# A change to a kernel

A Trainium2 kernel in Tile. Each change is traced through the code before it is run; then its result is given, and at the end why.

## The inputs

From the reference program:

~~~python
kernel_name = 'mk_xattn_seq_d4_seqx_r4_7b808c'
~~~

The reference program's inputs, by name, type and shape:

~~~text
x: float32 [8, 256, 512]
ctx_2048: float32 [8, 256, 512]
mask_1x1xSxS2_fc1: float32 [1, 1, 256, 256]
mask_Bx1xSxS2_ff1: float32 [8, 1, 256, 256]
L0_xattn_Wqkv0: float32 [3072, 256]
L0_xattn_Wqkv1: float32 [3072, 256]
L0_xattn_Winj0: float32 [3072, 256]
L0_xattn_Winj1: float32 [3072, 256]
L0_xattn_Wo: float32 [256, 1024]
L0_xattn_bo: float32 [256]
L0_xattn_r_w_bias: float32 [16, 64]
L1_xattn_ln1_w: float32 [512]
L1_xattn_ln1_b: float32 [512]
L1_xattn_ln2_w: float32 [512]
L1_xattn_ln2_b: float32 [512]
L1_xattn_maa_x: float32 [512]
L1_xattn_maa_w: float32 [512]
L1_xattn_maa_k: float32 [512]
L1_xattn_maa_v: float32 [512]
L1_xattn_maa_r: float32 [512]
L1_xattn_maa_g: float32 [512]
L1_xattn_maa_w1: float32 [512, 160]
L1_xattn_maa_w2: float32 [5, 32, 512]
L1_xattn_time_decay: float32 [512]
L1_xattn_decay_w1: float32 [512, 64]
L1_xattn_decay_w2: float32 [64, 512]
L1_xattn_faaaa: float32 [32, 16, 1]
L1_xattn_Wr: float32 [512, 512]
L1_xattn_Wk: float32 [512, 512]
L1_xattn_Wv: float32 [512, 512]
L1_xattn_Wg: float32 [512, 512]
L1_xattn_Wo: float32 [512, 512]
L1_xattn_gn_w: float32 [512]
L1_xattn_gn_b: float32 [512]
L1_xattn_fmaa_k: float32 [512]
L1_xattn_fmaa_r: float32 [512]
L1_xattn_fWk: float32 [512, 512]
L1_xattn_fWr: float32 [512, 512]
L1_xattn_fWv: float32 [512, 512]
L2_xattn_ln1_s: float32 [512]
L2_xattn_ln1_b: float32 [512]
L2_xattn_w_qkv: float32 [512, 1536]
L2_xattn_b_qkv: float32 [1536]
L2_xattn_w_ao: float32 [512, 512]
L2_xattn_b_ao: float32 [512]
L2_xattn_ln2_s: float32 [512]
L2_xattn_ln2_b: float32 [512]
L2_xattn_w_q: float32 [512, 512]
L2_xattn_b_q: float32 [512]
L2_xattn_w_kv: float32 [512, 1024]
L2_xattn_b_kv: float32 [1024]
L2_xattn_w_co: float32 [512, 512]
L2_xattn_b_co: float32 [512]
L2_xattn_ln3_s: float32 [512]
L2_xattn_ln3_b: float32 [512]
L2_xattn_w1: float32 [512, 2048]
L2_xattn_b1: float32 [2048]
L2_xattn_w2: float32 [2048, 512]
L2_xattn_b2: float32 [512]
L3_xattn_theta_w: float32 [128, 256]
L3_xattn_theta_b: float32 [128]
L3_xattn_phi_w: float32 [128, 256]
L3_xattn_phi_b: float32 [128]
L3_xattn_g_w: float32 [128, 256]
L3_xattn_g_b: float32 [128]
L3_xattn_w_w: float32 [256, 128]
L3_xattn_w_b: float32 [256]
L3_xattn_bn_gamma: float32 [256]
L3_xattn_bn_beta: float32 [256]
L3_xattn_bn_mean: float32 [256]
L3_xattn_bn_var: float32 [256]
~~~

## The kernel

This version passes the check below. Parts that the changes do not touch are left out, as marked.

~~~python
from contextlib import ExitStack
import numpy as np
import concourse.bass as bass
import concourse.tile as tile
from concourse import mybir
from concourse._compat import with_exitstack
from concourse.masks import make_identity
F32 = mybir.dt.float32
AF = mybir.ActivationFunctionType
ALU = mybir.AluOpType
AX = mybir.AxisListType
PSUM = bass.MemoryType.PSUM
P = 128
B, S, D = 8, 256, 512
ST = S // P
CT = D // P
# ... lines 17 to 50 left out
def ln_apply(g, xb, st_, xn):
    mv, rstd = st_
    for st in range(ST):
        g.nc.vector.tensor_scalar(
            xn[:, st, :], xb[:, st, :], mv[:, st, 0:1], rstd[:, st : st + 1],
            ALU.subtract, ALU.mult,
# ... lines 57 to 76 left out
class Filler:
    def __init__(self):
        self.at = {}
    def put(self, slot, fn):
        self.at.setdefault(slot, []).append(fn)
# ... lines 82 to 85 left out
        for at in sorted(k for k in self.at if k <= slot):
            self.run(at)
def stage_l0(g, pools):
    nc, tc, I = g.nc, g.tc, g.I
    X = {}
    DH, NP, L = 64, 8, D
    wp, wk, sm, ps = pools("l0w", 1), pools("l0", 2), pools("l0s", 4), g.psum("l0p")
# ... lines 93 to 99 left out
    def load_w(kind, b, i, ts=(0, 1), eng=nc.sync):
        for t in ts:
            shape = [P, 4, ST, P] if kind == "qk" else [P, 2, ST, 256]
            w = g.wpool.tile(shape, F32, tag="w", name="w" + kind)
            raw.setdefault((kind, b, i), []).append(w)
# ... lines 105 to 126 left out
    qs, ks, vs, vd, vrs, avs, pts = {}, {}, {}, {}, {}, {}, {}
    def qk_first(b, pr, t):
        zb, u = X[b], us[b]
        pp = ps.tile([P, L], F32, tag="mm", name="qkp", bufs=4)
        for ch in range(2):
            c = slice(ch * 256, ch * 256 + 256)
            for i, src in enumerate((zb, u)):
# ... lines 134 to 144 left out
    def act_sums(b):
# ... lines 146 to 158 left out
        def tile_(src, i):
            return lambda hf, k: src[:, k, hf * 256 + i * P : hf * 256 + (i + 1) * P]
        def sums(n):
            return lambda hf, k: t[n][:, k, hf, :]
        acts[b] = dict(enumerate(
# ... lines 164 to 169 left out
    def parts(kind, b, i):
        lo, hi = raw.pop((kind, b, i))
        if kind == "qk":
            a = [w.rearrange("p (h s) k o -> p s h (k o)", s=2)[:, s] for w in (lo, hi) for s in range(2)]
            return a, lambda t: [t.rearrange("p j (h l) -> p j h l", h=2)[:, j] for j in range(2)], (
                lambda w: lambda hf, k: w[:, hf, k * P : (k + 1) * P]
            )
        a = [w[:, s] for w in (lo, hi) for s in range(2)]
        return a, lambda t: [t.rearrange("p j (k l) -> p j k l", k=ST)[:, j] for j in range(2)], (
            lambda w: lambda hf, k: w[:, k, :]
        )
    def sums_tile(kind, b, i, n):
        pool, tag = ((g.wpool, "w"), (wk, "ws"))[n]
        t = pool.tile([P, 2, 512], F32, tag=tag, name="ws", bufs=(10, 3)[n])
        if first_use(kind, b, i):
            stores.append((kind, i, n, t))
            return t
        combos.setdefault((kind, b, i), []).append(t)
# ... lines 188 to 191 left out
    def load_sums(kind, b, i, n):
        t = sums_tile(kind, b, i, n)
        tc.keep_in_program_order(nc.sync.dma_start(out=t, in_=sd[kind, i][:, n]))
        if n:
            (a11, a12, _, a22), view, of = parts(kind, b, i)
            (s1, s2), (s3, s4) = map(view, combos[kind, b, i])
            combos[kind, b, i] = dict(enumerate(map(of, (a11, a12, s4, a22, s1, s2, s3)), 1))
    def weight_sums(kind, b, i):
        t = sums_tile(kind, b, i, 0)
        (a11, a12, a21, a22), view, of = parts(kind, b, i)
# ... lines 202 to 206 left out
    def weight_sums2(kind, b, i):
        view, of, (a11, a12, a21, a22, s1, s2) = combos.pop((kind, b, i))
# ... lines 209 to 212 left out
        combos[kind, b, i] = dict(enumerate(map(of, (a11, a12, s4, a22, s1, s2, s3)), 1))
    groups = {}
    def products(kind, b, i, *ns):
        bank = ps.tile([P, 2, 256], F32, tag="mm", name="gp", bufs=4)
        w, a = combos[kind, b, i], acts[b]
        for out, n in zip((bank[:, 0], bank[:, 1]), ns):
            for hf in range(2):
                for k in range(ST):
                    if kind == "qk":
                        nc.tensor.matmul(
                            out[:, hf * P : (hf + 1) * P], lhsT=w[n](hf, k), rhs=a[n](hf, k),
                            start=k == 0, stop=k == ST - 1,
                        )
                    elif hf == i % 2:
                        nc.tensor.matmul(out, lhsT=a[n](hf, k), rhs=w[n](hf, k), start=k == 0, stop=k == ST - 1)
# ... lines 228 to 258 left out
    def add(kind, i, out, x, y, biased, eng=nc.vector):
# ... lines 260 to 268 left out
    def scores(b, un, it):
        ic = slice(it * 64, (it + 1) * 64)
        sp = ps.tile([P, 2, L], F32, tag="s", name="sp", bufs=2)
# ... lines 272 to 280 left out
        maxs.append((sp, nmax, (b, un, it)))
    def exp():
        sp, nmax, of = maxs.pop(0)
# ... lines 284 to 291 left out
        exps.append((pe, ssum, of))
    maxs, exps, halves, probs = [], [], [], []
    def norm():
        pe, ssum, of = exps.pop(0)
        rinv = sm.tile([P, 2], F32, tag="rinv", name="rinv")
        nc.vector.reciprocal(rinv, ssum)
        nc.gpsimd.tensor_scalar(pe[:, 0, :], pe[:, 0, :], rinv[:, 0:1], 1.0, ALU.mult, ALU.mult)
        halves.append((pe, rinv, of))
    def norm2():
        pe, rinv, of = halves.pop(0)
        nc.scalar.mul(pe[:, 1, :], pe[:, 1, :], rinv[:, 1:2])
        probs.append((pe, of))
    def turn():
        pe, (b, un, it) = probs.pop(0)
        if it == 0:
            pts[b, un] = wk.tile([P, 8, 2, L], F32, tag="pt", name="pt", bufs=1)
        nc.vector.transpose(pts[b, un][:, it], pe)
# ... lines 309 to 325 left out
    def values(b, un):
        pt, vr = pts.pop((b, un)), vrs.pop((b, un))
        av = [ps.tile([P, 8, 32], F32, tag="mm", name="av", bufs=4) for _ in range(4)]
        for kb in range(16):
            for r in range(4):
                rows_ = slice(32 * r, 32 * r + 32)
                for h in range(2):
                    nc.tensor.matmul(
                        av[r][h * DH : (h + 1) * DH], lhsT=vr[rows_, kb, h * DH : (h + 1) * DH],
                        rhs=pt[rows_, :, h, 32 * kb : 32 * kb + 32], start=(kb == 0), stop=(kb == 15),
# ... lines 336 to 340 left out
    def load_wo(part):
        w = g.wpool.tile([P, 4, S], F32, tag="w", name="wo")
        wo.append(w)
# ... lines 344 to 347 left out
    def out_proj(b, n):
        part, mt, c, zb = n // 4, n % 4 // 2, slice(256 * (n % 2), 256 * (n % 2) + 256), X[b]
        op = ps.tile([P, 256], F32, tag="mm", name="op", bufs=4)
# ... lines 351 to 364 left out
    def norm_sum(b):
        zb = X[b]
        rows[b] = wk.tile([P, L], F32, tag="rs", name="zs", bufs=2)
        nc.gpsimd.tensor_tensor(rows[b], zb[:, 0, :], zb[:, 1, :], ALU.add)
    def norm_mean(b):
        zb = X[b]
        mp = ps.tile([P, L], F32, tag="mm", name="mp", bufs=4)
        nc.tensor.matmul(mp, lhsT=ones, rhs=rows.pop(b), start=True, stop=True)
        sq = [wk.tile([P, L], F32, tag="rs", name="sq", bufs=2) for _ in range(ST)]
        for k in range(ST):
            nc.vector.tensor_tensor(zb[:, k, :], zb[:, k, :], mp, ALU.subtract)
            nc.gpsimd.tensor_tensor(sq[k], zb[:, k, :], zb[:, k, :], ALU.mult)
        nc.gpsimd.tensor_tensor(sq[0], sq[0], sq[1], ALU.add)
        rows[b] = sq[0]
    def norm_var(b):
        zb = X[b]
        vp = ps.tile([P, L], F32, tag="mm", name="vp", bufs=4)
        nc.tensor.matmul(vp, lhsT=ones, rhs=rows.pop(b), start=True, stop=True)
        rs = wk.tile([P, L], F32, tag="rs", name="rs", bufs=2)
        nc.scalar.activation(rs, vp, AF.Ln, bias=g.eps)
        nc.scalar.activation(rs, rs, AF.Exp, scale=-0.5)
        rows[b] = rs
    def norm_scale(b, k):
        nc.gpsimd.tensor_tensor(X[b][:, k, :], X[b][:, k, :], rows[b], ALU.mult)
# ... lines 389 to 407 left out
    for b in range(B):
# ... lines 409 to 415 left out
        for i, at in enumerate((-8, -4, 0, 6)):
            put_group(s + at, "v", b, i)
        for i, at in enumerate((-10, -6, -2, 2, 4, 8, 10), 1):
# ... lines 419 to 421 left out
        for n, at in enumerate((12.1, 13.1, 14.1, 15.1, 20.6, 21.6, 22.6, 23.6)):
            fill.put(s + at, lambda b=b, n=n: out_proj(b, n))
        for part, at in enumerate((6.9, 15.4)):
# ... lines 425 to 435 left out
    fill.put(48.4, lambda: g.middle.early(sm, ps))
    for n, at in enumerate((114, 116, 117, 119, 119, 121, 123, 124, 125, 126, 127)):
        fill.put(1.5 * at + 0.9, lambda n=n: g.middle.fill.until(n - 30))
    every = [(b, un) for b in range(B) for un in range(NP // 2)]
# ... lines 440 to 443 left out
    for n in range(-1, len(every)):
# ... lines 445 to 450 left out
        if n >= 0:
            turn()
# ... lines 453 to 460 left out
        if nxt:
# ... lines 462 to 466 left out
            turn()
            turn()
        fill.until(t + 2.2)
        for step, its in ((2, (3,)), (3, (4, 5)), (4, (6,)), (5, (7,))):
# ... lines 471 to 473 left out
            for it in its if nxt else ():
                norm2()
                scores(*nxt, it)
                turn()
# ... lines 478 to 485 left out
MCONST = {
    "maa_w1": (CT, 160), "maa_w2p": (D,), "maa_w2g": (D,), "decay_w1": (CT, 64), "decay_w2": (D,),
    "s0": (B, CT, 2, 8),
    "bones": (P,), "bmean": (P,), "cmean": (P,),
    "esel": (4, P), "gsel": (4, 32),
# ... lines 491 to 496 left out
class Middle:
# ... lines 498 to 502 left out
    def load_consts(self):
        tc, g, cp = self.tc, self.g, self.cp
        nc, I = g.nc, g.I
        self.c, at = {}, 0
        tile_ = cp.tile([P, NMB], F32, tag="constb", name="mconstb")
        for name, shape in MCONST.items():
            if name == "s0":
# ... lines 510 to 527 left out
    def scale_consts(self):
        g = self.g
        nc = g.nc
        for ct in range(CT):
            nc.vector.tensor_scalar(
                self.c["bfa"][:, ct, :], self.c["bones"], g.pv("faaaa", ct), None, ALU.mult
            )
    def early(self, sm, ps):
        self.sm, self.ps, self.wk = sm, ps, None
        self.plan()
    def run(self, pools):
        self.wk, self.sm, psums = pools("tm", 2), pools("tms", 2), ExitStack()
        self.ps = psums.enter_context(self.tc.tile_pool(name="tmp", bufs=2, space=PSUM))
        return self.loop(psums)
    def plan(self):
        g, cp, wpool = self.g, self.cp, self.wpool
        nc, I = g.nc, g.I
        HS, NG = 16, 4
        w1, w2, w2g, d1, d2, s0, bones, bmean, cmean, esel, gsel, bfa = self.c.values()
        class sm:
            tile = staticmethod(lambda *a, **k: self.sm.tile(*a, **k))
        class ps:
            tile = staticmethod(lambda *a, **k: self.ps.tile(*a, **k))
        class wk:
            @staticmethod
            def tile(shape, dt, tag, name, **k):
                if self.wk is None:
                    return wpool.tile(shape, dt, tag="w", name=name)
                return self.wk.tile(shape, dt, tag=tag, name=name, **k)
        def xn(name):
            return wk.tile([P, CT, S], F32, tag="xn", bufs=6, name=name)
        def new(tag, bufs=2):
            return wk.tile([P, CT, S], F32, tag=tag, name=tag, bufs=bufs)
        bufs = [4]
        def mm(name):
            return ps.tile([P, 2, S], F32, tag="mm", name=name, bufs=bufs[0])
        def flat(bank):
            return bank.rearrange("p j s -> p (j s)")
        t_ = {}
# ... lines 567 to 577 left out
        def shift(b):
# ... lines 579 to 583 left out
            for ct in range(CT):
                nc.vector.scalar_tensor_tensor(
                    xf[:, ct, :], sx[:, ct, :], g.pv("maa_x", ct), xa[:, ct, :], ALU.mult, ALU.add
                )
        def lora(b):
            xf = t_.pop(("xxx", b))
            tp = mm("tp")
            for j, (lo, m) in enumerate(((0, P), (P, 32))):
# ... lines 592 to 600 left out
        def mixed(b, c2, *fs):
# ... lines 602 to 612 left out
            for (f, maa), mp in zip(fs, mps):
                for ct in (2 * c2, 2 * c2 + 1):
                    nc.vector.scalar_tensor_tensor(
                        t_[maa, b][:, ct, :], mp[:, ct % 2, :], g.pv(maa, ct), sx[:, ct, :],
                        ALU.add, ALU.mult,
# ... lines 618 to 632 left out
            for c2 in range(CT // 2):
                wp = mm("wp")
                for j in range(2):
                    ct = 2 * c2 + j
                    nc.tensor.matmul(
                        wp[:, j, :], lhsT=d2[:, ct * P : (ct + 1) * P], rhs=dt, start=True, stop=True
                    )
                for j in range(2):
                    ct = 2 * c2 + j
                    nc.scalar.activation(w[:, ct, :], wp[:, j, :], AF.Exp, bias=g.pv("time_decay", ct))
        def load(b, W):
            t_[W, b] = rows_of(g.weight(wpool, I["l1" + W + "T"], name=W))
        def proj(b, W, src, c2):
            pp = mm("proj")
            for j in range(2):
                o = (2 * c2 + j) * P
                for k in range(CT):
                    nc.tensor.matmul(
                        pp[:, j, :], lhsT=t_[W, b][k][:, o : o + P], rhs=src[:, k, :],
                        start=(k == 0), stop=(k == CT - 1),
                    )
            return pp
        def kvrg(b, nm, c2):
            if c2 == 0:
                t_[nm, b] = new(nm)
            d = t_[nm, b][:, 2 * c2 : 2 * c2 + 2, :]
            pp = proj(b, "W" + nm, t_["maa_" + nm, b], c2)
            if nm == "g":
                nc.scalar.activation(d, pp, AF.Tanh, scale=0.5)
                nc.vector.scalar_tensor_tensor(d, d, 1.0, pp, ALU.add, ALU.mult)
            else:
                nc.scalar.copy(d, pp)
        def bonus(b):
            rk = xn("rk")
            nc.gpsimd.tensor_tensor(rk, t_["r", b], t_["k", b], ALU.mult)
            hv = t_["hv", b] = new("hv", 1)
            for c2 in range(CT // 2):
                hp = mm("hp")
                for j in range(2):
                    ct = 2 * c2 + j
                    nc.tensor.matmul(hp[:, j, :], lhsT=bfa[:, ct, :], rhs=rk[:, ct, :], start=True, stop=True)
                c = slice(2 * c2, 2 * c2 + 2)
                nc.vector.tensor_tensor(hv[:, c, :], hp, t_["v", b][:, c, :], ALU.mult)
        def head_norm(b, c2):
            y = t_["y", b, c2]
            yc = mm("yc")
            nc.tensor.matmul(yc, lhsT=cmean, rhs=y, start=True, stop=True)
            sq = t_["sq", b] = wk.tile([P, 2, S], F32, tag="sq", name="sq")
            nc.scalar.activation(sq, yc, AF.Square)
            nc.scalar.copy(y, yc)
        def head_norm2(b, c2):
            sq = t_["sq", b]
            vp = mm("gvar")
            nc.tensor.matmul(vp, lhsT=bmean, rhs=sq, start=True, stop=True)
            nc.scalar.activation(sq, vp, AF.Ln, bias=g.eps)
            nc.scalar.activation(sq, sq, AF.Exp, scale=-0.5)
        def gated(b, c2):
            sq, y = t_["sq", b], t_["y", b, c2]
            nc.gpsimd.tensor_tensor(y, y, sq, ALU.mult)
            for j in range(2):
                ct = 2 * c2 + j
                nc.scalar.activation(
                    y[:, j, :], y[:, j, :], AF.Identity, bias=g.pv("gn_b", ct), scale=g.pv("gn_w", ct)
                )
        def gate(b, c2):
            c = slice(2 * c2, 2 * c2 + 2)
            g_ = t_["g", b]
            nc.vector.scalar_tensor_tensor(g_[:, c, :], g_[:, c, :], 0.5, t_["y", b, c2], ALU.mult, ALU.mult)
        def proj_s(b, W, src, st):
            pp = flat(mm("projs"))
            for k in range(CT):
                nc.tensor.matmul(
                    pp, lhsT=src[:, k, st * P : (st + 1) * P], rhs=t_[W, b][k],
                    start=(k == 0), stop=(k == CT - 1),
                )
            return pp
        def out_proj(b, st):
            xb = t_["xo", b]
            op = proj_s(b, "Wo", t_["g", b], st)
            nc.vector.tensor_tensor(xb[:, st, :], xb[:, st, :], op, ALU.add)
        vbs, rss, w4s, yps = {}, {}, {}, {}
        def spread(b, ct, hf):
            v_ = t_["v", b]
            vb = vbs[b, ct, hf] = ps.tile([P, NG, 2, S], F32, tag="vb", name="vb", bufs=1)
            for j in range(2):
                for n in range(NG):
                    r = slice(32 * n, 32 * n + 32)
                    nc.tensor.matmul(
                        vb[:, n, j, 1:S], lhsT=esel[r, 2 * hf + j, :], rhs=v_[r, ct, 0 : S - 1],
                        start=True, stop=True,
                    )
        def states(b, ct, hf):
            if hf == 0:
                w4 = w4s[b, ct] = wk.tile([P, 4, S], F32, tag="w4", name="w4")
                nc.scalar.memzero(w4[:, :, 0:1])
                nc.scalar.activation(
                    w4[:, :, 1:S], t_["w", b][:, ct : ct + 1, 0 : S - 1].to_broadcast([P, 4, S - 1]),
                    AF.Exp, scale=-1.0,
                )
            w4 = w4s[b, ct]
            kb = t_["k", b][:, ct : ct + 1, 0 : S - 1].to_broadcast([P, 4, S - 1])
            rb = t_["r", b][:, ct : ct + 1, :].to_broadcast([P, 4, S])
            vb = vbs.pop((b, ct, hf)).rearrange("p n j l -> p (n j) l")
            nc.vector.tensor_copy(vb[:, :, 0], s0[:, b, ct, hf])
            for n2 in range(2):
                h = vb[:, 4 * n2 : 4 * n2 + 4, 1:S]
                nc.vector.tensor_tensor(h, h, kb, ALU.mult)
            rss[b, ct, hf] = []
            for n2 in range(2):
                a = wk.tile([P, 4, S], F32, tag="a", name="a", bufs=6)
                nc.vector.tensor_tensor_scan(
                    a.rearrange("p n l -> p (n l)"), w4.rearrange("p n l -> p (n l)"),
                    vb[:, 4 * n2 : 4 * n2 + 4, :].rearrange("p n l -> p (n l)"), 0.0, ALU.mult, ALU.add,
                )
                rs = wk.tile([P, 4, S], F32, tag="a", name="rs", bufs=6)
                nc.gpsimd.tensor_tensor(rs, a, rb, ALU.mult)
                rss[b, ct, hf].append(rs)
        def gather(b, ct, hf):
            if hf == 0:
                yps[b, ct] = ps.tile([P, S], F32, tag="y", name="yp", bufs=1)
                if ct % 2 == 0:
                    t_["y", b, ct // 2] = wk.tile([P, 2, S], F32, tag="y", name="y", bufs=2)
            yp = yps[b, ct]
            rs2 = rss.pop((b, ct, hf))
            for j in range(2):
                for n in range(NG):
                    nc.tensor.matmul(
                        yp[32 * n : 32 * n + 32, :], lhsT=gsel[:, 2 * hf + j, :],
                        rhs=rs2[n // 2][:, 2 * (n % 2) + j, :],
                        start=(hf == 0 and j == 0), stop=(hf == 1 and j == 1),
                    )
            if hf == 1:
                nc.vector.tensor_tensor(
                    t_["y", b, ct // 2][:, ct % 2, :], yp, t_["hv", b][:, ct, :], ALU.add
                )
        def cm_norm(b):
            t_["st", b] = ln_stats(g, sm, t_["xo", b])
        def cm_normed(b):
            t_["cn", b] = ln_apply(g, t_["xo", b], t_.pop(("st", b)), wk.tile([P, ST, D], F32, tag="xn", bufs=6, name="cn"))
        def cm_norm_T(b):
            xs = t_["cs", b] = cp.tile([P, CT, S + 1], F32, tag="xs", name="cs", bufs=2)
            nc.scalar.copy(xs[:, :, 0:1], g.sh[:, 0, :, b : b + 1])
            transposed(g, mm, t_.pop(("cn", b)), "ln2_w", "ln2_b", xs, 1)
        def cm_mix(b):
            xs = t_.pop(("cs", b))
            xa = xs[:, :, 1 : S + 1]
            sx = new("csx", 1)
            nc.gpsimd.tensor_tensor(sx, xs[:, :, 0:S], xa, ALU.subtract)
            for nm in ("fmaa_k", "fmaa_r"):
                y = t_[nm, b] = xn(nm)
                for ct in range(CT):
                    nc.scalar.mul(y[:, ct, :], sx[:, ct, :], g.pv(nm, ct))
                nc.gpsimd.tensor_tensor(y, y, xa, ALU.add)
        def cm_k(b, c2):
            if c2 == 0:
                t_["kk", b] = new("kk", 1)
            d = t_["kk", b][:, 2 * c2 : 2 * c2 + 2, :]
            pp = proj(b, "fWk", t_["fmaa_k", b], c2)
            nc.scalar.activation(d, pp, AF.Relu)
            nc.scalar.activation(d, d, AF.Square, scale=0.5 ** 0.5)
        def cm_r(b, st):
            th = t_["th", b, st] = wk.tile([P, D], F32, tag="th", name="th")
            nc.scalar.activation(th, proj_s(b, "fWr", t_["fmaa_r", b], st), AF.Tanh, scale=0.5)
        def cm_v(b, st):
            th, xb = t_.pop(("th", b, st)), t_["xo", b]
            vp = proj_s(b, "fWv", t_["kk", b], st)
            nc.vector.scalar_tensor_tensor(th, th, 1.0, vp, ALU.add, ALU.mult)
            nc.gpsimd.tensor_tensor(xb[:, st, :], xb[:, st, :], th, ALU.add)
        def store(b):
            g.x2[b] = g.dram([P, ST, D], f"x2_{b}")
            nc.sync.dma_start(out=g.x2[b], in_=t_.pop(("xo", b)))
        HD, NH = 32, 4
        runs = [(pre, b) for pre in ("a_", "c_") for b in range(B)]
        pin = lambda ins: self.tc.keep_in_program_order(ins)
        def at_fetch(i):
            pre, b = runs[i]
            x = t_["axi", i] = wk.tile([P, ST, D], F32, tag="xi", name="axi", bufs=1)
            nc.sync.dma_start(out=x, in_={"a_": g.x2, "c_": g.x3, "m_": g.x4}[pre][b])
        def at_inputs(i):
            pre, b = runs[i]
            if pre == "a_":
                t_["mk", i], t_["mb", i] = t_["mask"]
                return
            enc = t_["src", i] = wk.tile([P, CT, S], F32, tag="kk", name="enc", bufs=1)
            nc.sync.dma_start(out=enc, in_=I["ctxT"][b].rearrange("(k p) s -> p k s", p=P))
            mk = t_["mk", i] = wk.tile([P, ST, S], F32, tag="th", name="mk")
            nc.sync.dma_start(out=mk, in_=I["mask_b"][b].rearrange("(t p) k -> p t k", p=P))
            mb = t_["mb", i] = wk.tile([P, ST, S], F32, tag="sq", name="mb")
            nc.gpsimd.tensor_scalar(mb, mk, 10000.0, -10000.0, ALU.mult, ALU.add)
        def at_norm(i):
            t_["ast", i] = ln_stats(g, sm, t_["axi", i])
        def at_normed(i):
            xn_ = wk.tile([P, ST, D], F32, tag="sx", name="axn", bufs=1)
            t_["axn", i] = ln_apply(g, t_.pop(("axi", i)), t_.pop(("ast", i)), xn_)
        def at_norm_T(i):
            pre, b = runs[i]
            ln = t_["ln", i] = cp.tile([P, CT, S], F32, tag="xs", name="ln", bufs=2)
            transposed(g, mm, t_.pop(("axn", i)), pre + "ln_s", pre + "ln_b", ln, 0)
            if pre == "a_":
                t_["src", i] = ln
        def at_q(i, c2):
            pre, b = runs[i]
            if c2 == 0:
                t_["aq", i] = wk.tile([P, CT, S], F32, tag="w", name="aq")
            pp = proj(0, pre + "wq", t_["ln", i], c2)
            for j in range(2):
                ct = 2 * c2 + j
                nc.vector.tensor_scalar(
                    t_["aq", i][:, ct, :], pp[:, j, :], g.pv(pre + "bq", ct), 1.0 / HD ** 0.5,
                    ALU.add, ALU.mult,
                )
        def at_k(i, c2):
            pre, b = runs[i]
            if c2 == 0:
                t_["ak", i] = wk.tile([P, CT, S], F32, tag="k", name="ak")
            pp = proj(0, pre + "wk", t_["src", i], c2)
            for j in range(2):
                ct = 2 * c2 + j
                nc.scalar.activation(
                    t_["ak", i][:, ct, :], pp[:, j, :], AF.Identity, bias=g.pv(pre + "bk", ct)
                )
        def at_v(i, st):
            pre, b = runs[i]
            if st == 0:
                t_["av", i] = wk.tile([P, ST, D], F32, tag="v", name="av")
            vp = proj_s(0, pre + "wv", t_["src", i], st)
            pin(nc.vector.tensor_tensor(t_["av", i][:, st, :], vp, g.rv[pre + "bv"], ALU.add))
        def at_residual(i):
            pre, b = runs[i]
            x = t_["axo", i] = new(("hv", "csx")[i % 2], 1).rearrange("p c s -> p (c s)").rearrange(
                "p (t d) -> p t d", t=ST
            )
            nc.sync.dma_start(out=x, in_=(g.x2 if pre == "a_" else g.x3)[b])
            for st in range(ST):
                nc.gpsimd.tensor_tensor(x[:, st, :], x[:, st, :], g.rv[pre + "bo"], ALU.add)
        def at_out(i, st):
            pre, b = runs[i]
            x = t_["axo", i]
            op = proj_s(0, pre + "wo", t_["cx", i], st)
            pin(nc.vector.tensor_tensor(x[:, st, :], x[:, st, :], op, ALU.add))
        def at_store(i):
            pre, b = runs[i]
            to = g.x3 if pre == "a_" else g.x4
            to[b] = g.dram([P, ST, D], f"x{pre}{b}")
            nc.sync.dma_start(out=to[b], in_=t_.pop(("axo", i)))
        def at_load(W, src, col):
            t_[W, 0] = rows_of(g.weight(wpool, I[src], col, W))
        def at_consts():
            late = cp.tile([P, NMB], F32, tag="constb", name="lconstb")
            mk, mb = (late[:, j * D : (j + 1) * D].rearrange("p (t s) -> p t s", t=ST) for j in range(2))
            nc.scalar.dma_start(out=mk, in_=I["mask_f"].rearrange("(t p) k -> p t k", p=P))
            nc.gpsimd.tensor_scalar(mb, mk, 10000.0, -10000.0, ALU.mult, ALU.add)
            t_["mask"] = mk, mb
            nc.scalar.dma_start(out=late[:, 2 * D : 4 * D], in_=I["rvec"][0 : 2 * D].partition_broadcast(P))
            g.rv["a_bv"], g.rv["a_bo"] = late[:, 2 * D : 3 * D], late[:, 3 * D : 4 * D]
        def at_consts2():
            late = cp.tile([P, NMC], F32, tag="constc", name="lconstc")
            nc.scalar.dma_start(out=late[:, 0 : NRV - 2 * D], in_=I["rvec"][2 * D :].partition_broadcast(P))
            for name, n in RVEC[2:]:
                c = RCOL[name] - 2 * D
                g.rv[name] = late[:, c : c + n]
        def scores(i, ct):
            sps = t_["sp", i, ct] = [mm("sp") for _ in range(NH)]
            for qt in range(ST):
                for h in range(NH):
                    r = slice(h * HD, (h + 1) * HD)
                    nc.tensor.matmul(
                        sps[h][:, qt, :], lhsT=t_["aq", i][r, ct, qt * P : (qt + 1) * P],
                        rhs=t_["ak", i][r, ct, :], start=True, stop=True,
                    )
        def masked(i, ct, h2):
            pe = t_["pe", i, ct, h2] = wk.tile([P, 2 * ST, S], F32, tag="a", name="pe", bufs=6)
            for h in range(2):
                pin(nc.vector.tensor_tensor(
                    pe[:, ST * h : ST * h + ST, :], t_["sp", i, ct][2 * h2 + h], t_["mk", i], ALU.mult
                ))
            pe4 = pe.rearrange("p (h t) s -> p h (t s)", h=2)
            b4 = t_["mb", i].rearrange("p t s -> p (t s)").unsqueeze(1).to_broadcast([P, 2, ST * S])
            pin(nc.gpsimd.tensor_tensor(pe4, pe4, b4, ALU.add))
        def exps(i, ct, h2):
            pe = t_["pe", i, ct, h2]
            nmax = sm.tile([P, 2 * ST], F32, tag="nmax", name="nmax", bufs=4)
            pin(nc.vector.tensor_reduce(nmax, pe, AX.X, ALU.max, negate=True))
            ssum = t_["ssum", i, ct, h2] = sm.tile([P, 2 * ST], F32, tag="ssum", name="ssum", bufs=4)
            for r in range(2 * ST):
                nc.scalar.activation(
                    pe[:, r, :], pe[:, r, :], AF.Exp, bias=nmax[:, r : r + 1],
                    accum_out=ssum[:, r : r + 1],
                )
        def divided(i, ct, h2):
            pe = t_["pe", i, ct, h2]
            rinv = sm.tile([P, 2 * ST], F32, tag="rinv", name="rinv", bufs=4)
            pin(nc.vector.reciprocal(rinv, t_.pop(("ssum", i, ct, h2))))
            for r in range(2 * ST):
                pin(nc.gpsimd.tensor_scalar(
                    pe[:, r, :], pe[:, r, :], rinv[:, r : r + 1], 1.0, ALU.mult, ALU.mult
                ))
        def transposes(i, ct):
            pe = t_.pop(("pe", i, ct, 0))
            pt = t_["pt", i, ct, 0] = wk.tile([P, 2, ST, S], F32, tag="r", name="pt")
            for h in range(2):
                tp = mm("tp")
                for kt in range(ST):
                    for qt in range(ST):
                        nc.tensor.transpose(
                            tp[:, kt, qt * P : (qt + 1) * P], pe[:, ST * h + qt, kt * P : (kt + 1) * P], g.ident
                        )
                nc.scalar.copy(pt[:, h], tp)
        def turn(i, ct):
            pe = t_.pop(("pe", i, ct, 1))
            dt = wk.tile([P, 4, S], F32, tag="xn", name="dt", bufs=6)
            pt = t_["pt", i, ct, 1] = wk.tile([P, 4, S], F32, tag="w4", name="pt")
            pin(nc.vector.transpose(
                dt.rearrange("p c (x q) -> p x c q", q=32), pe.rearrange("p x (k c q) -> p (x k) c q", k=ST, c=4)
            ))
            to = g.dram([4, 32, 4, S], f"pt{i}_{ct}")
            nc.sync.dma_start(out=to.rearrange("r k c f -> (r k) c f"), in_=dt)
            for c in range(4):
                nc.sync.dma_start(out=pt[32 * c : 32 * c + 32], in_=to[:, :, c].rearrange("r k f -> k r f"))
        def values(i, ct):
            pts = [t_.pop(("pt", i, ct, h2)) for h2 in range(2)]
            pts[1] = pts[1].rearrange("p r (h t k q) -> p h k t r q", h=2, t=ST, k=ST)
            if ct == 0:
                t_["cx", i] = wk.tile([P, CT, S], F32, tag="g", name="cx")
            cx = mm("cp")[:, 0, :]
            for kt in range(ST):
                for h in range(NH):
                    col = (NH * ct + h) * HD
                    nc.tensor.matmul(
                        cx[h * HD : (h + 1) * HD, :], lhsT=t_["av", i][:, kt, col : col + HD],
                        rhs=pts[h // 2][:, h % 2, kt], start=(kt == 0), stop=(kt == ST - 1),
                    )
            nc.scalar.copy(t_["cx", i][:, ct, :], cx)
        wk_, vr_, g_ = ((0, "maa_w"), (1, "maa_k")), ((2, "maa_v"), (3, "maa_r")), ((4, "maa_g"),)
        steps = [
            (-3.9, fetch, "xi", 1), (-1, norm), (-0.4, normed), (0.2, norm_T), (0.5, shift), (1.1, lora),
            (1.97, mixed, 0, *wk_), (2.97, mixed, 1, *wk_), (3.97, mixed, 0, *vr_), (4.97, mixed, 1, *vr_),
            (5.97, mixed, 0, *g_), (6.97, mixed, 1, *g_),
            (4.2, decay), (4.1, kvrg, "k", 0), (5.2, decay2), (5.1, kvrg, "k", 1),
            (5.5, kvrg, "v", 0), (6.1, kvrg, "v", 1), (6.3, kvrg, "r", 0), (7.1, kvrg, "r", 1),
            (8.5, kvrg, "g", 0), (10.3, kvrg, "g", 1), (10.7, bonus),
            (13.4, head_norm, 0), (14.3, head_norm2, 0), (14.9, gated, 0), (15.8, gate, 0),
            (15, fetch, "xo", 2), (17.2, head_norm, 1), (18.05, head_norm2, 1), (18.6, gated, 1), (19.1, gate, 1),
        ]
        after = [
            (19.5, out_proj, 0), (19.8, out_proj, 1),
            (21, cm_norm), (21.6, cm_normed), (21.9, cm_norm_T), (22, cm_mix),
            ((23.4, 25.4, 24.4), cm_k, 0), ((24.3, 25.6, 24.6), cm_k, 1),
            ((23.7, 28.4, 26.4), cm_r, 0), ((26.2, 28.6, 26.6), cm_r, 1),
            ((27.2, 30.4, 28.4), cm_v, 0), ((28.5, 30.6, 28.6), cm_v, 1), ((29.6, 31.6, 29.6), store),
        ]
        def when(b, at):
            if b == 0 and at in FIRST:
                return FIRST.index(at) - 30
            return 8 * (b - 1) + (at[max(0, b - B + 3)] if isinstance(at, tuple) else at)
        FIRST = [-3.9, -1, -0.4, 0.2, 0.5, 1.1, 1.97, 2.97, 3.97, 4.97, 5.97, 6.97]
        fill = self.fill = Filler()
        for b in range(B):
            for at, fn, *args in steps + after:
                fill.put(when(b, at), lambda b=b, fn=fn, args=args: fn(b, *args))
        A0 = 8 * B
        for i in range(len(runs)):
            for at, fn, *args in (
                (-7.1, at_fetch), (-5.95, at_inputs), (-6.6, at_norm), (-5.9, at_normed), (-5.3, at_norm_T),
                (-4.8, at_q, 0), (-3.8, at_q, 1), (-2.8, at_k, 0), (-2.3, at_k, 1), (-1.3, at_v, 0), (-0.8, at_v, 1),
                (3.9, at_residual), (5.2, at_out, 0), (5.6, at_out, 1), (6.3, at_store),
            ):
                fill.put(A0 + CT * i + at, lambda i=i, fn=fn, args=args: fn(i, *args))
        runs.append(("m_", 0))
        for at, fn in ((-6.1, at_fetch), (-5.6, at_norm), (-4.9, at_normed), (-4.3, at_norm_T)):
            fill.put(A0 + CT * (2 * B) + at, lambda fn=fn: fn(2 * B))
        fill.put(58, at_consts)
        fill.put(70, at_consts2)
        uses = [
            ("Wk", 4.1, 5.1), ("Wv", 5.5, 6.1), ("Wr", 6.3, 7.1), ("Wg", 8.5, 10.3), ("Wo", 19.5, 19.8),
            ("fWk", (23.4, 25.4, 24.4), (24.3, 25.6, 24.6)), ("fWr", (23.7, 28.4, 26.4), (26.2, 28.6, 26.6)),
            ("fWv", (27.2, 30.4, 28.4), (28.5, 30.6, 28.6)),
        ]
        spans = []
        for b in range(B):
            for W, lo, hi in uses:
                spans.append((when(b, lo), when(b, hi), lambda b=b, W=W: load(b, W)))
        for pre, i, q, kv, o in (("a_", 0, "w_qkv", "w_qkv", "w_ao"), ("c_", B, "w_q", "w_kv", "w_co")):
            c = D if q == kv else 0
            for W, lo, hi, src, col in (
                ("wq", -4.8, -3.8, q, 0), ("wk", -2.8, -2.3, kv, c), ("wv", -1.3, -0.8, kv, c + D), ("wo", 5.2, 5.6, o, 0)
            ):
                lo, hi = A0 + CT * i + lo, A0 + CT * (i + B - 1) + hi
                spans.append((lo, hi, lambda W=pre + W, src=src, col=col: at_load(W, src, col)))
        spans.sort(key=lambda x: x[0])
        free = [-9.0, -9.0, -2.9, -0.9, 2.3]
        for lo, hi, fn in spans:
            free.sort()
            at = free.pop(0)
            assert at < lo, (at, lo)
            fill.put(at + 0.01, fn)
            free.append(hi)
        def loop(psums):
            every = [(b, ct, hf) for b in range(B) for ct in range(CT) for hf in range(2)]
            bufs[0] = 3
            fill.until(-0.001)
            spread(*every[0])
            for n, at in enumerate(every):
                states(*at)
                fill.until(n + 0.95)
                if n:
                    gather(*every[n - 1])
                fill.until(n + 0.99)
                if n + 1 < len(every):
                    spread(*every[n + 1])
            gather(*every[-1])
            psums.close()
            self.ps = psums.enter_context(self.tc.tile_pool(name="atp", bufs=8, space=PSUM))
            bufs[0] = 8
            every = [(i, ct) for i in range(2 * B) for ct in range(CT)]
            for at in every[:2]:
                scores(*at)
                masked(*at, 0)
                masked(*at, 1)
            for h2 in range(2):
                exps(*every[0], h2)
                divided(*every[0], h2)
            fill.until(A0 + 0.5)
            for n, at in enumerate(every):
                one, two = every[n + 1 : n + 2], every[n + 2 : n + 3]
                for nxt in one:
                    exps(*nxt, 0)
                    exps(*nxt, 1)
                turn(*at)
                for nxt in two:
                    scores(*nxt)
                for h2 in range(2):
                    for nxt in two:
                        masked(*nxt, h2)
                    if h2 == 0:
                        transposes(*at)
                    for nxt in one:
                        divided(*nxt, h2)
                fill.until(A0 + n + 0.5)
                if n:
                    values(*every[n - 1])
                fill.until(A0 + n + 0.99)
            values(*every[-1])
            fill.until(999)
            psums.close()
            return t_["ln", 2 * B]
        self.loop = loop
def stage_mlp(g, wk, sm, ps, ln0, l3):
    load, phi_g, product, theta, y, output = l3
    nc, X = g.nc, g.X
    lns, acts, w1s, w2s, hs, groups, sums, t_ = {0: ln0}, {}, {}, {}, {}, {}, {}, {}
    def mm(name):
        return ps.tile([P, 2, S], F32, tag="mm", name=name, bufs=4)
    def norm(b):
        t_["st", b] = ln_stats(g, sm, X[b])
    def normed(b):
        xn = wk.tile([P, ST, D], F32, tag="xn", name="xn", bufs=1)
        t_["xn", b] = ln_apply(g, X[b], t_.pop(("st", b)), xn)
    def norm_T(b):
        lns[b] = wk.tile([P, CT, S], F32, tag="xs", name="ln")
        transposed(g, mm, t_.pop(("xn", b)), "m_ln_s", "m_ln_b", lns[b], 0)
    def bias(b):
        for st in range(ST):
            nc.gpsimd.tensor_tensor(X[b][:, st, :], X[b][:, st, :], g.rv["b2"], ALU.add)
    def right_sums(t, b11, b12, b21, b22):
        t1, t2, t3, t4 = t
        nc.gpsimd.tensor_tensor(t1, b12, b11, ALU.subtract)
        nc.vector.tensor_tensor(t2, b22, t1, ALU.subtract)
        nc.gpsimd.tensor_tensor(t3, b22, b12, ALU.subtract)
        nc.vector.tensor_tensor(t4, b21, t2, ALU.subtract)
        return dict(enumerate((b11, b21, b22, t4, t1, t2, t3), 1))
    def left_sums(t, a11, a12, a21, a22):
        s1, s2, s3, s4 = t
        nc.gpsimd.tensor_tensor(s1, a21, a22, ALU.add)
        nc.vector.tensor_tensor(s2, s1, a11, ALU.subtract)
        nc.gpsimd.tensor_tensor(s3, a11, a21, ALU.subtract)
        nc.vector.tensor_tensor(s4, a12, s2, ALU.subtract)
        return dict(enumerate((a11, a12, s4, a22, s1, s2, s3), 1))
    def tiles(shape, tag, bufs):
        return [wk.tile(shape, F32, tag=tag, name=f"{tag}{n}", bufs=bufs) for n in (1, 2, 3, 4)]
    def act_sums(b):
        ln, p = lns.pop(b), (slice(0, P), slice(P, S))
        acts[b] = right_sums(
            tiles([P, 2, P], "ts", 8), *(ln[:, 2 * k : 2 * k + 2, p[i]] for k in range(2) for i in range(2))
        )
    def w1_sums(b, q):
        c = slice(q % 2 * S, q % 2 * S + S)
        w1s[b, q] = left_sums(
            tiles([P, 2, S], "ws", 13),
            *(g.w[f"w1_{2 * half + q // 2}"][k][:, :, c] for half in range(2) for k in range(2)),
        )
    def w2_sums(b, q):
        lo, hi = (g.w[f"w2_{2 * half + q // 2}"][q % 2] for half in range(2))
        w2s[b, q] = right_sums(
            tiles([P, 2, S], "ws", 13), *(w[:, :, c * S : c * S + S] for w in (lo, hi) for c in range(2))
        )
    def first(b, q, *ns):
        bank, w, a = mm("proj"), w1s[b, q], acts[b]
        for i, n in enumerate(ns):
            for j in range(2):
                for k in range(2):
                    nc.tensor.matmul(
                        bank[:, i, j * P : (j + 1) * P], lhsT=w[n][:, k, j * P : (j + 1) * P], rhs=a[n][:, k, :],
                        start=k == 0, stop=k == 1,
                    )
        return bank.rearrange("p i (j s) -> p i j s", j=2)
    def part(name, shape, tag, bufs):
        return wk.tile(shape, F32, tag=tag, name=name, bufs=bufs)
    def combine(b1, b2, outs, shape, tag, bufs):
        s15 = part("s15", [P, 2, *shape], "s15", 1)
        nc.scalar.copy(s15, b1)
        nc.vector.tensor_tensor(outs[0], b2[:, 0], s15[:, 0], ALU.add)
# ... lines 1145 to 1165 left out
    def first_plain(b, q):
        c = q % 2 * S
        banks = [mm("proj") for _ in range(2)]
        for half, bank in enumerate(banks):
# ... lines 1170 to 1174 left out
    def inner(b, q, x_lo, x_hi, lo, hi):
        for half, (x, t) in enumerate(((x_lo, lo), (x_hi, hi))):
# ... lines 1177 to 1185 left out
    def second(b, q, *ns):
        if q == 0 and 1 in ns:
            sums[b] = [ps.tile([P, 2, S], F32, tag="s", name=f"mo{i}", bufs=4) for i in range(4)]
# ... lines 1189 to 1202 left out
    every = [(b, q) for b in range(B) for q in range(4)]
# ... lines 1204 to 1207 left out
    for n, (b, q) in enumerate(every):
        if n + 2 < len(every):
            w1_sums(*every[n + 2])
        if q == 0 and b + 1 < B:
            norm(b + 1)
        if q == 1:
            bias(b)
            if b + 1 < B:
# ... lines 1216 to 1223 left out
        if q == 2 and b + 1 < B:
# ... lines 1225 to 1237 left out
    for b in range(B):
        if b + 2 < B:
            load(b + 2)
        if b + 1 < B:
            phi_g(b + 1)
        y(b)
        if b + 1 < B:
# ... lines 1245 to 1247 left out
def stage_l3(g, cp, wk, sm, ps):
    nc, X, I, out = g.nc, g.X, g.I, g.out
# ... lines 1250 to 1253 left out
    nc.vector.tensor_tensor(sc, sc, g.pv2("bn_gamma"), ALU.mult)
    sh = cp.tile([P, ST], F32, name="bn_sh")
    nc.vector.tensor_tensor(sh, g.pv2("w_b"), g.pv2("bn_mean"), ALU.subtract)
    nc.vector.tensor_tensor(sh, sh, sc, ALU.mult)
    nc.vector.tensor_tensor(sh, sh, g.pv2("bn_beta"), ALU.add)
    t_ = {}
    def bank(name):
        return ps.tile([P, D], F32, tag="mm", name=name, bufs=4)
    def row(name):
        return wk.tile([P, D], F32, tag="ws", name=name, bufs=13)
# ... lines 1264 to 1267 left out
    def phi_g(b):
        u = t_.pop(("u", b))
        pg = t_["pg", b] = [row("pg").rearrange("p (j s) -> p j s", j=2) for _ in range(2)]
        for m2 in range(2):
# ... lines 1272 to 1279 left out
            nc.vector.tensor_tensor(
                pg[m2], pp,
                g.rv["pg_b"].unsqueeze(1).to_broadcast([P, 2, S]), ALU.add,
# ... lines 1283 to 1313 left out
def fused_layers(ctx: ExitStack, tc: tile.TileContext, I, out):
    nc = tc.nc
    g = Ctx()
    g.nc, g.tc, g.I, g.out = nc, tc, I, out
# ... lines 1318 to 1330 left out
    g.sh = gp.tile([P, 2, CT, B], F32, name="sh")
    nc.gpsimd.dma_start(out=g.sh, in_=I["sh"])
    stack = ExitStack()
    def pools(name, bufs):
        return stack.enter_context(tc.tile_pool(name=name, bufs=bufs))
    def psum(name):
        return stack.enter_context(tc.tile_pool(name=name, bufs=2, space=PSUM))
    g.psum = psum
    def weight(pool, src, col=0, name="w"):
        src, halves = src.rearrange("(k p) o -> p k o", p=P), []
        for i in (0, 2):
            halves.append(pool.tile([P, 2, D], F32, tag="w", name=name))
# ... lines 1343 to 1355 left out
    X = g.X = [xp.tile([P, ST, D], F32, name=f"X{b}") for b in range(B)]
    wk = ctx.enter_context(tc.tile_pool(name="wk", bufs=2))
    sm = ctx.enter_context(tc.tile_pool(name="sm", bufs=2))
    wpool2 = ctx.enter_context(tc.tile_pool(name="weights2", bufs=6))
    g.w = {}
    for n, (w, b) in enumerate(((1, 0), (1, 2), (2, 0), (2, 2), (1, 1), (1, 3), (2, 1), (2, 3))):
        src, col = (I["w1"], b * D) if w == 1 else (I["w2"][b * D : (b + 1) * D, :], 0)
        g.w[f"w{w}_{b}"] = weight(wpool if n < 5 else wpool2, src, col, f"w{w}_{b}")
    for b in range(B):
# ... lines 1365 to 1372 left out
    ps = ctx.enter_context(tc.tile_pool(name="ps", bufs=2, space=PSUM))
    with tc.manual_schedule(engines={mybir.EngineType.PE}):
        stage_mlp(g, wk, sm, ps, ln0, stage_l3(g, sm, wk, sm, ps))
def host_layout(i):
# ... lines 1377 to 1383 left out
    a = {
        "x": x, "ctx": c, "ctxT": np.ascontiguousarray(c.transpose(0, 2, 1)),
        "mask_f": np.asarray(i["mask_1x1xSxS2_fc1"]).reshape(S, S),
        "mask_b": np.asarray(i["mask_Bx1xSxS2_ff1"]).reshape(B, S, S),
# ... lines 1388 to 1392 left out
    for nm in ("Wr", "Wk", "Wv", "Wg", "Wo", "fWk", "fWr", "fWv"):
# ... lines 1394 to 1402 left out
    a["sh"] = np.ascontiguousarray(c[:, 0:2].reshape(B, 2, CT, P).transpose(3, 1, 2, 0))
    s0 = c[:, 2:18].reshape(B, CT, P, 4, 2, 2).transpose(2, 0, 1, 4, 3, 5)
    a["s0"] = s0.reshape(P, B, CT, 2, 8)
# ... lines 1406 to 1410 left out
    a["esel"] = np.stack([((t4 == t)[:, None] & (th[:, None] == hs[None, :])) for t in range(4)], 1).astype(f)
# ... lines 1412 to 1437 left out
def kernel(**inputs):
# ... lines 1439 to 1448 left out
    out = nc.dram_tensor("out_0_dram", (B, S, D), F32, kind="ExternalOutput").ap()
# ... lines 1450 to 1453 left out
~~~

## The check

Each version is built for the chip and then run in the instruction-level simulator with its race detector on. The run must end, and the outputs must be finite and agree with the reference within bounds. A version can fail by a data race, a semaphore race, a deadlock, NaN or inf, wrong values, a read of memory that it has not written, or a refusal by the build. The simulator fills memory that was never written with NaN and refuses most reads of bytes that still belong to an earlier tile. Tile gives a tile its slot at its first write; tiles of one tag take their slots in the order in which the code first writes them, while other ready work may be reordered; a deadlock over slots is found when the kernel is built.

## Change 1, to the kernel above

~~~diff
--- before.py
+++ after.py
@@ -713,12 +713,14 @@
         vbs, rss, w4s, yps = {}, {}, {}, {}
         def spread(b, ct, hf):
             v_ = t_["v", b]
-            vb = vbs[b, ct, hf] = ps.tile([P, NG, 2, S], F32, tag="vb", name="vb", bufs=1)
+            vbs[b, ct, hf] = []
             for j in range(2):
+                vb = ps.tile([P, NG, S], F32, tag="vb", name="vb", bufs=2)
+                vbs[b, ct, hf].append(vb)
                 for n in range(NG):
                     r = slice(32 * n, 32 * n + 32)
                     nc.tensor.matmul(
-                        vb[:, n, j, 1:S], lhsT=esel[r, 2 * hf + j, :], rhs=v_[r, ct, 0 : S - 1],
+                        vb[:, n, 1:S], lhsT=esel[r, 2 * hf + j, :], rhs=v_[r, ct, 0 : S - 1],
                         start=True, stop=True,
                     )
         def states(b, ct, hf):
@@ -730,21 +732,19 @@
                     AF.Exp, scale=-1.0,
                 )
             w4 = w4s[b, ct]
-            kb = t_["k", b][:, ct : ct + 1, 0 : S - 1].to_broadcast([P, 4, S - 1])
-            rb = t_["r", b][:, ct : ct + 1, :].to_broadcast([P, 4, S])
-            vb = vbs.pop((b, ct, hf)).rearrange("p n j l -> p (n j) l")
-            nc.vector.tensor_copy(vb[:, :, 0], s0[:, b, ct, hf])
-            for n2 in range(2):
-                h = vb[:, 4 * n2 : 4 * n2 + 4, 1:S]
-                nc.vector.tensor_tensor(h, h, kb, ALU.mult)
+            kb = t_["k", b][:, ct : ct + 1, 0 : S - 1].to_broadcast([P, NG, S - 1])
+            rb = t_["r", b][:, ct : ct + 1, :].to_broadcast([P, NG, S])
+            s0_ = s0[:, b, ct, hf].rearrange("p (n j) -> p n j", j=2)
             rss[b, ct, hf] = []
-            for n2 in range(2):
-                a = wk.tile([P, 4, S], F32, tag="a", name="a", bufs=6)
+            for j, vb in enumerate(vbs.pop((b, ct, hf))):
+                nc.vector.tensor_copy(vb[:, :, 0], s0_[:, :, j])
+                nc.vector.tensor_tensor(vb[:, :, 1:S], vb[:, :, 1:S], kb, ALU.mult)
+                a = wk.tile([P, NG, S], F32, tag="a", name="a", bufs=6)
                 nc.vector.tensor_tensor_scan(
                     a.rearrange("p n l -> p (n l)"), w4.rearrange("p n l -> p (n l)"),
-                    vb[:, 4 * n2 : 4 * n2 + 4, :].rearrange("p n l -> p (n l)"), 0.0, ALU.mult, ALU.add,
+                    vb.rearrange("p n l -> p (n l)"), 0.0, ALU.mult, ALU.add,
                 )
-                rs = wk.tile([P, 4, S], F32, tag="a", name="rs", bufs=6)
+                rs = wk.tile([P, NG, S], F32, tag="a", name="rs", bufs=6)
                 nc.gpsimd.tensor_tensor(rs, a, rb, ALU.mult)
                 rss[b, ct, hf].append(rs)
         def gather(b, ct, hf):
@@ -758,7 +758,7 @@
                 for n in range(NG):
                     nc.tensor.matmul(
                         yp[32 * n : 32 * n + 32, :], lhsT=gsel[:, 2 * hf + j, :],
-                        rhs=rs2[n // 2][:, 2 * (n % 2) + j, :],
+                        rhs=rs2[j][:, n, :],
                         start=(hf == 0 and j == 0), stop=(hf == 1 and j == 1),
                     )
             if hf == 1:
~~~

### Trace

1. The diff, hunk by hunk.
 - `spread`: one PSUM tile `[P, NG, 2, S]`, tag `vb`, bufs=1, becomes two tiles `[P, NG, S]`, tag `vb`, bufs=2, one per `j`. The matmul output moves from `vb[:, n, j, 1:S]` to `vb[:, n, 1:S]`.
 - `states`: loops over the two tiles by `j`. The `s0` column is split by `rearrange("p (n j) -> p n j", j=2)`. The multiply by `kb`, the scan and the `rb` multiply each run once per `j`. The tag `a` tiles keep shape `[P, 4, S]`.
 - `gather`: the rhs index goes from `rs2[n // 2][:, 2 * (n % 2) + j, :]` to `rs2[j][:, n, :]`.

2. PSUM space. The old tile was 4·2·256·4 = 8192 bytes, four banks, one slot. The new tile is 4·256·4 = 4096 bytes, two banks, and two slots make four banks. Beside it in pool `tmp`, `mm` has `bufs[0] = 3` at 2 KiB each, three banks, and `y` takes one padded bank. The total is 4 + 3 + 1 = 8, exactly the PSUM size, as before. Space holds.

3. Slot order of `vb`. At the start, `spread(*every[0])` writes tile j=0 in slot 0 and tile j=1 in slot 1. `states(0)` reads both, their last reader being `tensor_tensor_scan`. Then `spread(*every[1])` takes slot 0 when the j=0 scan is done and slot 1 when the j=1 scan is done. A middle trip n=30 is the same: `states(30)` precedes `spread(31)` in code, and both readers depend only on earlier work. For the last, n=63, `n + 1 < len(every)` is false and nothing new is taken. No cycle arises from this tag.

4. Slot order of tag `a`. The old loop took a, rs, a, rs, and the new loop takes a, rs, a, rs, with bufs=6. The rs tiles are released by `gather`, one trip later. Live at the peak: two old rs tiles, plus a, rs, a, rs, which is six. This count and order are unchanged by the diff.

5. Do the values still line up? Old flat index was 4·n2 + m over `(n j)`, so n = 2·n2 + m//2 and j = m%2. `gather` read `rs2[n//2][:, 2*(n%2)+j]`, which is (n, j). Now list entry `j` has row `n`, and `rs2[j][:, n, :]` is the same (n, j). Example n=3, j=1: old rs2[1] row 3, flat 7; new rs2[1] row 3. For `s0`, `s0[:, b, ct, hf]` is `[P, 8]` in `(n j)` order, as the old copy to `vb[:, :, 0]` used it, and `s0_[:, 3, 1]` is element 7. The mapping agrees.

6. Is anything read before it is written? The scan reads all of `vb`: columns 1 to 255 come from the matmuls for each n, and column 0 from `tensor_copy(vb[:, :, 0], s0_[:, :, j])`. `w4[:, :, 0:1]` is zeroed by `memzero`, so the scan restarts at each of the four rows of 256, and `w4` has equal rows, so regrouping does not matter. Every element has a writer.

7. Operand legality. The multiply reads one PSUM tensor (`vb`) and one SBUF broadcast (`kb`), and writes fp32 to PSUM. The scan takes SBUF `w4` and PSUM `vb` and writes SBUF. The GpSimd multiply touches `a`, `rb`, `rs`, all SBUF. Each matmul output is 255 fp32 columns: n=0 covers bytes 4 to 1023, n=1 bytes 1028 to 2047 of bank 0; n=2 and n=3 fill bank 1 alike. No output crosses a bank.

8. Bank sharing among the matmuls of `spread`. The operands are `lhsT=esel[r, 2 * hf + j, :]` and `rhs=v_[r, ct, 0 : S - 1]` with `r = slice(32 * n, 32 * n + 32)`. So K = 32 and the row tile is 32n: n=0 uses array rows 0-31, n=1 rows 32-63, n=2 rows 64-95, n=3 rows 96-127. The output covers all 128 partitions, so every quadrant.
 Old layout: `vb[:, n, j, :]` put n in a 2048-byte stride, so bank n was written only by row tile n, twice, for j=0 and j=1. Each bank belonged to one row tile.
 New layout: the stride of n is 1024 bytes. In tile j=0, bank 0 gets n=0 (row tile 0) and then n=1 (row tile 32); bank 1 gets n=2 (row tile 64) and n=3 (row tile 96). Tile j=1 repeats it.

9. Does anything order the n=0 write before the n=1 write? Both are TensorE instructions, adjacent in the queue, of the same tile. The Trainium skill's PSUM page says that different row tiles may not access one PSUM bank at the same time, that software must synchronise them, and that two such writes into one bank × quadrant raise the collision error, with wrong sums in narrow cases. Its TensorE page shows matmuls of distinct row groups starting about 4 ns apart and running concurrently. In-order completion does not help, since the two streams overlap while 255 columns drain.
 Could a dependency between them be inserted automatically? Pairs on TensorE get queue order only, which is stated to be insufficient across row tiles; the stated cure is to give each row tile its own PSUM tile. Disjoint columns do not help, because the conflict is by bank.
 The surrounding code keeps to one row tile per bank: attention `scores` uses `sps[h]`, one `mm` bank per 32-row slice, and the first stage's `values` uses `av[r]`, one tile per `r`. The new `spread` breaks it on its first pass.

10. Accumulation bits. Each matmul is alone with `start=True, stop=True`. Clearing bank 0's bits by n=1 harms nothing, since no later matmul adds to n=0. No fault comes from here.

11. Cross-engine accesses to `vb`. `tensor_copy` for j=0 waits on the matmuls of its own tile; while it runs, TensorE may write tile j=1, which lies in different banks. Tiles of two banks each are bank aligned, so VectorE and TensorE are kept apart, and reuse waits for the scan. Nothing further here.

12. `gather` matmuls: `gsel[:, ...]` has K = 128, and outputs go to partitions 32n of `yp`, different column tiles of one bank, which are allowed. Only the rhs index changed.

13. Weighing. Arithmetic, shapes, slots and space hold. The one fault is step 8: row tiles 0 and 32 (then 64 and 96) write into one bank with nothing between them, in every call of `spread`, starting with the first. It would be met before any value reaches an output, so the forecast is a PSUM bank conflict reported as a race. The remaining doubt is whether the detector covers row-tile pairs with disjoint columns.

Verdict before the run: it fails with a data race (chance of passing: 10 in 100).

### Result

The version failed with a data race.

~~~text
PsumBankConflict: PSUM bank conflict (core 0): PE WRITE(vb_14653) and the earlier PE WRITE(vb_14653) both use PSUM bank 3, partitions 0-31, and nothing orders them: the earlier instruction is PE instruction #7713 and engine PE is only synchronized with PE instructions through #7688. PSUM collision: two Tensor Engine matmuls from different row tiles (stationary operands at SBUF partitions 0 and 32, tiling mode 32x128) write the same PSUM bank quadrant (partitions 0-127 and 0-127) without ordering. The PE array runs different row tiles of one tiling mode concurrently; on trn2 this is NRT error 1004 (PSUM_COLLISION) at 4 or more fp32 columns per matmul and silently wrong sums at 1-2 columns.
Prior Instruction I-14654 :  PE Matmult wait:S[DMASW3_49]>=32 out=[dt.float32@vb_14653_set+1:[[1024, 128], [1, 255]]] in=[dt.float32@v_14587_set:[[1024, 32], [1, 255]], dt.float32@mconstc_2197_set+896:[[2048, 32], [1, 128]]] start_tensor_calc=True stop_tensor_calc=True tile_size=(32, 128) tile_position=(0, 0) 
Current Instruction I-14655 :  PE Matmult out=[dt.float32@vb_14653_set+257:[[1024, 128], [1, 255]]] in=[dt.float32@v_14587_set+32768:[[1024, 32], [1, 255]], dt.float32@mconstc_2197_set+66432:[[2048, 32], [1, 128]]] start_tensor_calc=True stop_tensor_calc=True tile_size=(32, 128) tile_position=(32, 0) 
~~~

## Trying a fix

Steps 8 and 9 found it. Instructions I-14654 and I-14655 are the `n=0` and `n=1` matmuls of the first `j=0` tile: offsets 1 and 257 share bank 3, stationary partitions are 0 and 32. Splitting by pairs of `n` gives each row tile its own bank.

~~~diff
--- before.py
+++ after.py
@@ -715,13 +715,14 @@
             v_ = t_["v", b]
             vbs[b, ct, hf] = []
-            for j in range(2):
-                vb = ps.tile([P, NG, S], F32, tag="vb", name="vb", bufs=2)
+            for n2 in range(2):
+                vb = ps.tile([P, 2, 2, S], F32, tag="vb", name="vb", bufs=2)
                 vbs[b, ct, hf].append(vb)
-                for n in range(NG):
-                    r = slice(32 * n, 32 * n + 32)
-                    nc.tensor.matmul(
-                        vb[:, n, 1:S], lhsT=esel[r, 2 * hf + j, :], rhs=v_[r, ct, 0 : S - 1],
-                        start=True, stop=True,
-                    )
+                for j in range(2):
+                    for n in (2 * n2, 2 * n2 + 1):
+                        r = slice(32 * n, 32 * n + 32)
+                        nc.tensor.matmul(
+                            vb[:, n % 2, j, 1:S], lhsT=esel[r, 2 * hf + j, :], rhs=v_[r, ct, 0 : S - 1],
+                            start=True, stop=True,
+                        )
         def states(b, ct, hf):
             if hf == 0:
@@ -735,8 +736,9 @@
             kb = t_["k", b][:, ct : ct + 1, 0 : S - 1].to_broadcast([P, NG, S - 1])
             rb = t_["r", b][:, ct : ct + 1, :].to_broadcast([P, NG, S])
-            s0_ = s0[:, b, ct, hf].rearrange("p (n j) -> p n j", j=2)
+            s0_ = s0[:, b, ct, hf]
             rss[b, ct, hf] = []
-            for j, vb in enumerate(vbs.pop((b, ct, hf))):
-                nc.vector.tensor_copy(vb[:, :, 0], s0_[:, :, j])
+            for n2, vb in enumerate(vbs.pop((b, ct, hf))):
+                vb = vb.rearrange("p n j l -> p (n j) l")
+                nc.vector.tensor_copy(vb[:, :, 0], s0_[:, 4 * n2 : 4 * n2 + 4])
                 nc.vector.tensor_tensor(vb[:, :, 1:S], vb[:, :, 1:S], kb, ALU.mult)
                 a = wk.tile([P, NG, S], F32, tag="a", name="a", bufs=6)
@@ -759,5 +761,5 @@
                     nc.tensor.matmul(
                         yp[32 * n : 32 * n + 32, :], lhsT=gsel[:, 2 * hf + j, :],
-                        rhs=rs2[j][:, n, :],
+                        rhs=rs2[n // 2][:, 2 * (n % 2) + j, :],
                         start=(hf == 0 and j == 0), stop=(hf == 1 and j == 1),
                     )
~~~

Each `[P, 2, 2, S]` tile still takes two banks, and `n % 2` picks the bank, so both `j` writes there come from one row tile. Reuse waits for the scan. Two slots keep the total at eight banks, and tag `a` keeps its order and count. The new risk is indexing: `s0_`, the multiply, the scan and `gather` all use `(n j)` rows again, so values should agree. Little else is left to fail. Chance of passing: 93 in 100.

The patched version passed the check.

The pass confirms values, space and slot order for two `vb` tiles in two slots with one row tile per bank. The patched version was not run on a chip. The patch cures the fault and adds no wait; it keeps the split and `bufs=2`, and gives up only the grouping by `j`. `scores` in `Middle` and `values` in `stage_l0` already give each row tile its own tile, so no other printed place needs mending.

## Why change 1 failed

The deciding rule stands in the Trainium skill's PSUM page and in the message: two row tiles of one tiling mode must not write one bank × quadrant unordered, and queue order on TensorE is not enough. Before the change, the 2048-byte stride of `n` in `[P, NG, 2, S]` kept each bank to one row tile. A chip would be harmed: the message gives error 1004 on trn2 for such a pair at 4 or more fp32 columns per matmul, and these write 255; this kernel itself was not run there.

The trace in hindsight. Steps 8 and 9 decided it, with the 1024-byte stride, the row tile at 32n and the rule on queue order; both hold. Step 13 left open whether the detector covers row-tile pairs at disjoint columns. The result settles that: it does, within one tile. The failing version was built and reached the race detector, so the build found no fault of space or deadlock over slots (steps 2 to 4). The patched version then ran to the end with the same two slots of two banks. It does not test step 5's mapping by `j`, since it returned to rows in `(n j)` order; that mapping rests on the recount in the trace. Step 6's point holds in the patched version too: its pass shows that the scan read no element without a writer.

To carry over. When a PSUM tile filled by matmuls from different row tiles is reshaped, recount which row tiles write each bank × quadrant; disjoint columns and TensorE queue order do not separate two row tiles of one tiling mode.
